# A change to a kernel

A Trainium2 kernel in raw Bass. Each change is traced through the code before it is run; then its result is given, and at the end why.

## The inputs

The reference program's inputs, by name, type and shape:

~~~text
x: float32 [16, 512, 128]
adj: float32 [512, 512]
L0_gnn_node_vec1: float32 [512, 10]
L0_gnn_node_vec2: float32 [10, 512]
L0_gnn_W: float32 [896, 128]
L0_gnn_b: float32 [128]
L1_gnn_W1: float32 [256, 128]
L1_gnn_b1: float32 [256]
L1_gnn_g1: float32 [256]
L1_gnn_be1: float32 [256]
L1_gnn_W2: float32 [128, 256]
L1_gnn_b2: float32 [128]
L1_gnn_g2: float32 [128]
L1_gnn_be2: float32 [128]
L2_gnn_Wg0: float32 [128, 128]
L2_gnn_bg0: float32 [128]
L2_gnn_Wg1: float32 [128, 128]
L2_gnn_bg1: float32 [128]
L2_gnn_Wih: float32 [4, 512, 128]
L2_gnn_Whh: float32 [4, 512, 128]
L2_gnn_bih: float32 [4, 512]
L2_gnn_bhh: float32 [4, 512]
L3_gnn_alpha_train: float32 [512]
L3_gnn_w: float32 [128, 128]
L3_gnn_d: float32 [128]
L3_gnn_fc_in_w: float32 [128, 128]
L3_gnn_fc_in_b: float32 [128]
~~~

## The kernel

This version passes the check below. Parts that the changes do not touch are left out, as marked.

~~~python
from contextlib import ExitStack
from math import comb
import concourse.bass as bass
from concourse import mybir
F32 = mybir.dt.float32
F32R = mybir.dt.float32r
ALU = mybir.AluOpType
ACT = mybir.ActivationFunctionType
AX_X = mybir.AxisListType.X
P = 128
B = 16
N = 512
D = 128
NT = N // P
HID = 256
HT = HID // P
SKIPS = 4
GB = 2
G = B // GB
STEPS = 8
DT = 1.0 / STEPS
EPS = 1e-5
# ... lines 23 to 26 left out
def need(eng, sem, value):
    if isinstance(value, int) and value <= 0:
        return
    eng.wait_ge(sem, value)
class Chain:
    def __init__(self, eng, sem):
        self.eng, self.sem, self.base, self.n = eng, sem, 0, 0
    def link(self, ins):
        self.n += 1
        ins.then_inc(self.sem, 1)
        self.eng.wait_ge(self.sem, self.base + self.n)
def f32(ap):
    return ap.bitcast(F32)
def program(nc, x_t, adj_n, adj_t, nv1_t, nv2, l0_w, l0_b, w1_t, bn1, w2_t, bn2, wg, bg0, bg1,
            wih_t, whh_t, bih, bhh, alpha, l3_w_t, l3_d, fc_w, fc_b, eye, out):
    o2_dram = nc.dram_tensor("o2_spill", (B, P, N), F32, kind="Internal").ap()
    x1_dram = nc.dram_tensor("x1_spill", (B, P, N), F32, kind="Internal").ap()
    x2_dram = nc.dram_tensor("x2_spill", (B, P, N), F32, kind="Internal").ap()
    with ExitStack() as whole:
        def sem(name):
            return whole.enter_context(nc.semaphore(name))
        def sb(name, shape, dt=F32):
            return whole.enter_context(nc.sbuf_tensor(name, shape, dt))
        exponent = whole.enter_context(nc.sbuf_tensor("exponent", [P, 8], F32))
        psum = whole.enter_context(nc.psum_tensor("psum", [P, 8, 512], F32))
        banks = [psum[:, i, :] for i in range(8)]
        ident = whole.enter_context(nc.sbuf_tensor("ident", [P, P], F32))
        scale2 = whole.enter_context(nc.sbuf_tensor("scale2", [P, 1], F32))
        shift2 = whole.enter_context(nc.sbuf_tensor("shift2", [P, 1], F32))
# ... lines 56 to 67 left out
        xt, x1 = sb("xt", [P, 2, N]), sb("x1", [P, 2, NT, D])
# ... lines 69 to 71 left out
        first_half(nc, sem, psum, banks, ident, exponent, scale2, shift2, x_t, adj_n, adj_t, nv1_t, nv2, l0_w, l0_b,
                   w1_t, bn1, w2_t, bn2, eye, wg, wih_t, whh_t, bih, bhh, adj_h, adj_l, wih_h, wih_l, whh_h, whh_l,
                   wg_h, wg_l, gate_bias, row_sums, x1_dram, o2_dram, raw, xt, x1, small, small_in, steps)
        second_half(nc, sem, psum, wg_parts, banks, ident, exponent, scale2, shift2, adj_h, adj_l, wih_h, wih_l, whh_h, whh_l,
                    wg_h, wg_l, gate_bias, row_sums, x1_dram, o2_dram, x2_dram, raw, xt, x1, small, steps, out)
class Roots:
    def __init__(self, asked, rooted, exponent):
        self.asked, self.rooted, self.exponent, self.base, self.n = asked, rooted, exponent, 0, 0
    def ask(self, dve, ins):
        self.n += 1
        ins.then_inc(self.asked, 1)
        dve.wait_ge(self.rooted, self.base + self.n)
    def answer(self, nc, pool, ap):
        self.n += 1
        pool.wait_ge(self.asked, self.base + self.n)
        nc.gpsimd.tensor_tensor(ap, ap, self.exponent[:, 0:ap.shape[-1]], ALU.pow).then_inc(self.rooted, 1)
def moments(nc, chain, stats, mv, tiles):
    even, odd = stats[:, 0:tiles, 0:3], stats[:, 0:tiles, 3:6]
    nc.vector.tensor_tensor(mv[:, 0, :], even[:, :, 1], odd[:, :, 1], ALU.add)
    nc.vector.tensor_tensor(mv[:, 1, :], even[:, :, 1], odd[:, :, 1], ALU.subtract)
    chain.link(nc.vector.tensor_tensor(mv[:, 2, :], even[:, :, 2], odd[:, :, 2], ALU.add))
    nc.vector.tensor_scalar(mv[:, 0, :], mv[:, 0, :], -0.5, None, ALU.mult)
    nc.vector.tensor_scalar(mv[:, 2, :], mv[:, 2, :], 1.0 / D, EPS, ALU.mult, ALU.add)
    chain.link(nc.vector.scalar_tensor_tensor(out=mv[:, 1, :], in0=mv[:, 1, :], scalar=0.25, in1=mv[:, 1, :],
                                              op0=ALU.mult, op1=ALU.mult))
class Norm:
    def __init__(self, sb, name, tiles):
        self.tiles = tiles
        self.stats, self.mv = sb(name + "_stats", [P, tiles, 6]), sb(name + "_mv", [P, 3, tiles])
        self.rstd, self.shift = sb(name + "_rstd", [P, tiles]), sb(name + "_shift", [P, tiles])
PAIRED = B // 2
# ... lines 103 to 107 left out
def first_half(nc, sem, psum, banks, ident, exponent, scale2, shift2, x_t, adj_n, adj_t, nv1_t, nv2, l0_w, l0_b,
               w1_t, bn1, w2_t, bn2, eye, wg, wih_t, whh_t, bih, bhh, adj_h, adj_l, wih_h, wih_l, whh_h, whh_l,
               wg_h, wg_l, gate_bias, row_sums, x1_dram, o2_dram, raw, xt, x1, small, small_in, steps):
    RANK = nv2.shape[0]
    with ExitStack() as ctx:
        def sb(name, shape, dt=F32):
            return ctx.enter_context(nc.sbuf_tensor(name, shape, dt))
# ... lines 115 to 120 left out
        x1h, x1l = (shared[:, 1, 2 * i:2 * i + 2, :].rearrange("p i (t d) -> p i t d", d=D) for i in range(2))
        ahat_h, ahat_l = shared[:, 2, :, :], shared[:, 3, :, :]
        w1h, w1l = sb("w1h", [P, HID], F32R), sb("w1l", [P, HID], F32R)
        w2 = sb("w2", [P, HT, D])
# ... lines 125 to 127 left out
        bn1s, bn2s = sb("bn1s", [P, 3, HT]), sb("bn2s", [P, 3])
# ... lines 129 to 135 left out
        z = sb("z", [P, HT, B, N])
# ... lines 137 to 145 left out
        zstats = sb("zstats", [P, HT, B, 6])
        stats, mv = sb("stats", [P, 2 * NT, 6]), sb("mv", [P, 3, 2 * NT])
        rstd, shift = sb("rstd", [P, 2 * NT]), sb("shift", [P, 2 * NT])
        zmv, sc1, sh1 = sb("zmv", [P, HT, 2]), sb("sc1", [P, HT]), sb("sh1", [P, HT])
        o2 = xt
        ostats, omv = sb("ostats", [P, B, 6]), sb("omv", [P, 2])
# ... lines 152 to 156 left out
        asked, rooted = sem("asked"), sem("rooted")
# ... lines 158 to 160 left out
        dve1, pe_setup = sem("dve1"), sem("pe_setup")
# ... lines 162 to 169 left out
        shift_ready = sem("shift_ready")
        x1_ready, x1_hi, x1_lo, x1_stored = sem("x1_ready"), sem("x1_hi"), sem("x1_lo"), [sem("x1_stored0"), sem("x1_stored1")]
        agg_done, agg_hi, agg_lo = sem("agg_done"), sem("agg_hi"), sem("agg_lo")
        z_done, z_kept, z_counted = sem("z_done"), sem("z_kept"), sem("z_counted")
        bn1_ready = sem("bn1_ready")
        r_ready, row_summed = sem("r_ready"), sem("row_summed")
        o2_done, o2_kept, o2_counted, o2_stored = sem("o2_done"), sem("o2_kept"), sem("o2_counted"), [sem("o2_stored0"), sem("o2_stored1")]
        k_alpha, rates_ready, cols_ready, k_bc, rates_spread, an_ready, at_ready = (
            sem(k) for k in ("k_alpha", "rates_ready", "cols_ready", "k_bc", "rates_spread", "an_ready", "at_ready"))
        nat_hi, nat_lo, at_hi, sums_spread = sem("nat_hi"), sem("nat_lo"), sem("at_hi"), sem("sums_spread")
# ... lines 180 to 185 stand in the diff
                + [(wg_h[:], wg_l[:], wgs[:])])
        def kept_in(q):
            return range(2 * (q - 2), 2 * (q - 1)) if 2 <= q < PAIRED else range(0)
        def scaled_block(t, k):
            first = 3 * (t % 2)
            if k < 2:
                return psum[:, first + 2, :].rearrange("p (i k d) -> p i k d", i=2, k=2)[:, :, k, :]
# ... lines 193 to 196 left out
        def stores_before(b, par):
            return 8 * (b - par)
        def phase_a(slot):
            for q in range(PAIRED + 2):
                slot(q, q < PAIRED, q + 1 < PAIRED, 1 <= q <= PAIRED, q >= 2)
        @block.sync
        def _(sp):
# ... lines 204 to 208 left out
            for dst, src in ((w1raw, w1_t), (w2[:], w2_t), (bn1s[:], bn1), (bn2s[:], bn2), (wgs[:], wg), (bihs[:], bih), (bhhs[:], bhh)):
                sp.dma_start(dst, src).then_inc(c_rest, 16)
            def slot(q, now, more, one, two):
                if more:
# ... lines 213 to 219 left out
                if one and now:
                    for i in range(2):
                        sp.wait_ge(x1_ready, 2 * q - 1 + i)
                        sp.dma_start(x1_dram[2 * q - 2 + i], x1[:, i, :, :].rearrange("p t d -> p (t d)")).then_inc(x1_stored[i], 16)
# ... lines 224 to 228 left out
            def spill(b, par):
                sp.wait_ge(o2_kept, b + 1)
                sp.dma_start(o2_dram[b], o2[:, par, :]).then_inc(o2_stored[par], 16)
            sp.wait_ge(kept_lo, len(KEPT))
            sp.dma_start(logits, adj_n).then_inc(c_an, 16)
            for b in range(B - 2):
                spill(b, b % 2)
            for par in range(2):
                sp.wait_ge(x1_stored[par], 16 * (B // 2 - 1))
                sp.wait_ge(o2_stored[par], 16 * (B // 2 - 1))
# ... lines 239 to 241 left out
        def _(pool):
            roots = Roots(asked, rooted, exponent)
            nc.gpsimd.memset(exponent[:], -0.5).then_inc(exponent_ready, 1)
            pool.wait_ge(exponent_ready, 1)
            def split_x(q, i):
                pool.wait_ge(xt_hi, 2 * q + i + 1)
                nc.gpsimd.tensor_tensor(xtl[:, i, :], xt[:, i, :], f32(xth[:, i, :]), ALU.subtract).then_inc(xt_lo, 1)
# ... lines 249 to 252 left out
            def split_x1(q, i):
                pool.wait_ge(x1_hi, 2 * q + i + 1)
                nc.gpsimd.tensor_tensor(x1l[:, i, :, :], x1[:, i, :, :], f32(x1h[:, i, :, :]), ALU.subtract).then_inc(x1_lo, 1)
            def low_ahat(t):
                pool.wait_ge(ahat_hi, t + 1)
                nc.gpsimd.tensor_tensor(ahat_l[:, t, :], ahat[:, t, :], f32(ahat_h[:, t, :]), ALU.subtract).then_inc(ahat_lo, 1)
            def low_w1():
                pool.wait_ge(w1_hi, 1)
                nc.gpsimd.tensor_tensor(w1l[:], w1raw, f32(w1h[:]), ALU.subtract).then_inc(w1_lo, 1)
            def low_kept(n):
# ... lines 263 to 270 stand in the diff
                    if kept:
                        low_kept(kept[t])
                    if now:
                        add_bias(q, t)
                    if q == 1:
                        low_ahat(2 + t)
                    elif one and q < PAIRED:
                        split_x1(q - 1, t)
                if q == 0:
                    roots.answer(nc, pool, dinv[:])
                if now:
                    add_bias(q, 2)
                if more:
# ... lines 284 to 289 stand in the diff
                    split_x(q + 1, 1)
                if q == 0:
                    low_ahat(0)
# ... lines 293 to 301 stand in the diff
                split_x(0, i)
            pool.wait_ge(c_adjt, 16)
            for t in range(NT):
                ins = nc.gpsimd.tensor_tensor(diag[:, t, :], tile(adjt[:, t, :], t), ident[:], ALU.mult)
            ins.then_inc(diag_ready, 1)
            pool.wait_ge(bias_ready, 1)
            phase_a(slot)
# ... lines 309 to 312 left out
            def less_identity():
                pool.wait_ge(c_an, 16)
                pool.wait_ge(kept_lo, len(KEPT))
                for t in range(NT):
                    nc.gpsimd.tensor_tensor(tile(at[:, t, :], t), tile(at[:, t, :], t), ident[:], ALU.subtract)
                    ins = nc.gpsimd.tensor_tensor(tile(an[:, t, :], t), tile(an[:, t, :], t), ident[:], ALU.subtract)
                ins.then_inc(an_ready, 1)
                pool.wait_ge(an_ready, 1)
            def scale_t(t):
                pool.wait_ge(rates_spread, 1)
                nc.gpsimd.tensor_tensor(at[:, t, :], at[:, t, :], rates_bc, ALU.mult).then_inc(at_ready, 1)
            def low_t(t):
                pool.wait_ge(at_hi, t + 1)
                nc.gpsimd.tensor_tensor(at_l[:, t, :], at[:, t, :], f32(at_h[:, t, :]), ALU.subtract)
# ... lines 327 to 334 stand in the diff
            pool.wait_ge(rates_ready, 1)
            spread_diagonal(1, rates)
            less_identity()
            for t in range(NT):
                scale_t(t)
            pool.wait_ge(rates_spread, 2)
            nc.gpsimd.tensor_scalar(sums_bc, rows_bc[:], -1.0, None, ALU.add).then_inc(sums_spread, 1)
# ... lines 342 to 350 left out
            roots.answer(nc, pool, scale2[:])
        @block.scalar
        def _(act):
# ... lines 354 to 357 left out
            def split_x(q, i):
                act.wait_ge(xt_loaded[i], 16 * (q + 1))
                need(act, prod_done, NT * q)
                nc.scalar.copy(xth[:, i, :], xt[:, i, :]).then_inc(xt_hi, 1)
            def relu_logits(t):
                act.wait_ge(pe_setup, t + 1)
                nc.scalar.activation(logits[:, t, :], banks[4 + t][:], ACT.Relu).then_inc(logits_ready, 1)
# ... lines 365 to 391 left out
            for i in range(2):
                ins = nc.scalar.copy(bias_rows[:, i, :], tile(banks[3][:], 0))
# ... lines 394 to 398 left out
                nc.scalar.activation(mix[:, q % 2, :, t, :], scaled_block(t, 1), ACT.Identity,
                                     scale=coef[:, 0, t:t + 1]).then_inc(scaled, 1)
            def spread_dinv():
                act.wait_ge(rooted, 1)
                for t in range(NT):
                    ins = nc.scalar.activation(diag[:, t, :], ident[:], ACT.Identity, scale=dinv[:, t:t + 1])
# ... lines 405 to 411 stand in the diff
                    k = NT * i + t
                    ins = nc.scalar.activation(x1[:, i, t, :], mix[:, q % 2, i, t, :], ACT.Identity,
                                               scale=rstd[:, k:k + 1], bias=shift[:, k:k + 1])
# ... lines 415 to 421 stand in the diff
                act.wait_ge(agg_done, 2 * q + i + 1)
                need(act, z_done, HT * (2 * q - 1 + i))
                nc.scalar.copy(aggh[:, i, :], AGG[i][:]).then_inc(agg_hi, 1)
            def keep_z(q, i):
                b = 2 * q + i
                for h in range(HT):
                    act.wait_ge(z_done, HT * b + h + 1)
                    if b == B - 1:
                        act.wait_ge(z_counted, B)
# ... lines 431 to 440 left out
            def split_kept(n):
                if n == NT:
                    act.wait_ge(c_again, 32)
                high, low, whole = KEPT[n]
                nc.scalar.copy(high, whole).then_inc(kept_hi, 1)
            def slot(q, now, more, one, two):
                if now:
                    scale_first(q, 0)
# ... lines 449 to 455 stand in the diff
                    sum_columns((2, 3))
                if q == 1:
# ... lines 458 to 466 stand in the diff
                    norm(q - 1, 1, range(NT))
                if now:
                    scale_first(q, 2)
                if two:
                    keep_z(q - 2, 1)
                if one and now:
                    split_x1(q - 1, 1)
                if now:
# ... lines 475 to 477 left out
                if more:
# ... lines 479 to 486 left out
                for n in kept_in(q):
# ... lines 488 to 492 left out
            act.wait_ge(kept_lo, len(KEPT))
            act.wait_ge(c_small, 16 * len(small))
            nc.scalar.activation(small["alphas"][:], small["alphas"][:], ACT.Sigmoid).then_inc(k_alpha, 1)
            act.wait_ge(bn1_ready, 1)
            def relu(b):
                for h in range(HT):
                    nc.scalar.activation(z[:, h, b, :], z[:, h, b, :], ACT.Relu,
                                         bias=sh1[:, h:h + 1], scale=sc1[:, h:h + 1]).then_inc(r_ready, 1)
            def keep_spread(v):
                act.wait_ge(k_bc, v + 1)
                if v == 0:
                    nc.scalar.copy(rows_bc[:], banks[2][:]).then_inc(rates_spread, 1)
                else:
                    nc.scalar.copy(rates_bc, banks[3][:]).then_inc(rates_spread, 1)
# ... lines 507 to 515 left out
            for b in range(B):
# ... lines 517 to 520 left out
        def _(dve):
            chain = Chain(dve, dve1)
            roots = Roots(asked, rooted, exponent)
# ... lines 524 to 528 left out
            def logits_max(t):
                dve.wait_ge(logits_ready, t + 1)
                chain.link(nc.vector.reduce_max(smax[:, 0, t:t + 1], logits[:, t, :], AX_X))
# ... lines 532 to 534 left out
            nc.vector.tensor_tensor(wmix_l[:], wmix, f32(wmix_h[:]), ALU.subtract).then_inc(weights_ready, 1)
# ... lines 536 to 539 left out
            chain.link(nc.vector.reduce_sum(coef[:, 0, 0:NT - 1], adjn[:, 0:NT - 1, :], AX_X))
# ... lines 541 to 544 left out
            chain.link(nc.vector.reciprocal(smax[:, 3, :], smax[:, 2, :]))
            chain.link(nc.vector.tensor_tensor(coef[:, 2, :], smax[:, 2, :], smax[:, 3, :], ALU.mult))
            chain.link(nc.vector.tensor_tensor(coef[:, 3, :], coef[:, 2, :], coef[:, 2, :], ALU.mult))
            def ask_dinv():
# ... lines 549 to 551 left out
                chain.link(nc.vector.tensor_tensor(deg[:, 2, :], coef[:, 0, :], deg[:, 0, :], ALU.add))
                chain.link(nc.vector.tensor_tensor(deg[:, 3, :], deg[:, 2, :], deg[:, 1, :], ALU.subtract))
                nc.vector.tensor_scalar(dinv[:], deg[:, 3, :], 1.0, None, ALU.add).then_inc(asked, 1)
            def scale_ahat(tiles):
                dve.wait_ge(dinv_spread, 1)
                dve.wait_ge(pe_setup, NT + 1)
                for t in tiles:
                    nc.vector.scalar_tensor_tensor(out=ahat[:, t, :], in0=adjt[:, t, :], scalar=dinv[:, t:t + 1],
                                                   in1=banks[7][:], op0=ALU.mult, op1=ALU.mult).then_inc(ahat_scaled, 1)
# ... lines 561 to 564 left out
            def combine(q, t):
                m = mix[:, q % 2, :, t, :]
                dve.wait_ge(scaled, NT * q + t + 1)
                for k in (2, 3, 4):
                    chain.link(nc.vector.scalar_tensor_tensor(out=m, in0=scaled_block(t, k), scalar=coef[:, k - 1, t:t + 1],
                                                              in1=m, op0=ALU.mult, op1=ALU.add))
                nc.vector.tensor_tensor(m, m, scaled_block(t, 0), ALU.add).then_inc(mixed, 1)
            def count_z(q, i):
                b = 2 * q + i
                for h in range(HT):
                    if b == B - 1:
                        dve.wait_ge(z_done, HT * b + h + 1)
                        ins = nc.vector.bn_stats(zstats[:, h, b, :], z_banks(q, i)[h][:])
                    else:
                        dve.wait_ge(z_kept, HT * b + h + 1)
                        ins = nc.vector.bn_stats(zstats[:, h, b, :], z[:, h, b, :])
                ins.then_inc(z_counted, 1)
            def count_mix(q, tiles):
                for t in tiles:
                    dve.wait_ge(biased, NT * q + t + 1)
                    for i in range(2):
                        ins = nc.vector.bn_stats(stats[:, NT * i + t, :], mix[:, q % 2, i, t, :])
                return ins
            def low_agg(q, i):
# ... lines 589 to 606 stand in the diff
                    combine(q, 1)
                if q == 0:
# ... lines 609 to 618 stand in the diff
                    combine(q, 2)
                if q == 1:
                    low_x1(0, 1)
                if now:
                    count_mix(q, (0, 1))
                    combine(q, 3)
                    count_mix(q, (2,))
# ... lines 626 to 629 left out
                if now:
                    need(dve, x1_ready, 2 * q)
                    chain.link(count_mix(q, (NT - 1,)))
                    moments(nc, chain, stats, mv, 2 * NT)
                    nc.vector.tensor_tensor(rstd[:], mv[:, 1, :], mv[:, 2, :], ALU.add).then_inc(asked, 1)
                if q == 0:
                    scale_ahat((2, 3))
                if two:
                    count_z(q - 2, 1)
# ... lines 639 to 661 stand in the diff
                                               op0=ALU.mult, op1=ALU.subtract).then_inc(nat_lo, 1)
            for b in range(B):
# ... lines 664 to 679 stand in the diff
        @block.tensor
        def _(pe):
            def keep_busy(times, bank):
                operand = wmix_h[:].rearrange("p k d -> p (k d)")
                for _ in range(times):
                    pe.matmul(banks[bank][:], wmix_h[:, 0, :], operand[:, 0:N], start=True, stop=True)
            pe.wait_ge(ones_ready, 1)
            for _ in range(4):
                pe.matmul(tile(banks[0][:], 0), ones[:], ones[:], start=True, stop=True)
            pe.wait_ge(c_nv, 32)
            for t in range(NT):
                pe.matmul(banks[4 + t][:], tile(nv1s, t), nv2s, start=True, stop=True).then_inc(pe_setup, 1)
            pe.wait_ge(c_w, 48)
            pe.matmul(tile(banks[3][:], 0), ones[0:1, :], bias0[:], start=True, stop=True).then_inc(bias_spread, 1)
            pe.wait_ge(weights_ready, 1)
            def products(q, t):
# ... lines 696 to 698 left out
                need(pe, mixed, NT * q + t - 1)
# ... lines 700 to 706 left out
            def hidden(q, i):
                if q >= PAIRED - 2:
                    pe.wait_ge(agg_lo, 2 * q + i + 1)
                    pe.wait_ge(mixed, NT * PAIRED)
                    pe.wait_ge(z_kept, HT * (2 * (q - 1) + i + 1))
                elif i == 0:
                    pe.wait_ge(agg_lo, 2 * q + 2)
                else:
                    pe.wait_ge(z_kept, HT * (2 * q + 1))
                for h in range(HT):
                    matmul3(pe, z_banks(q, i)[h][:], (tile(w1h[:], h), tile(w1l[:], h)), (aggh[:, i, :], aggl[:, i, :]),
                            True, True).then_inc(z_done, 1)
            def aggregate(q, i):
                pe.wait_ge(x1_lo, 2 * q + i + 1)
                if q < PAIRED - 1:
                    need(pe, z_kept, HT * 2 * q)
                else:
                    pe.wait_ge(agg_lo, 2 * q - 1 + i)
                for t in range(NT):
                    if q == 0 and i == 0:
                        pe.wait_ge(ahat_lo, t + 1)
                    mm = matmul3(pe, AGG[i][:], (x1h[:, i, t, :], x1l[:, i, t, :]), (ahat_h[:, t, :], ahat_l[:, t, :]),
                                 t == 0, t == NT - 1)
                mm.then_inc(agg_done, 1)
            def slot(q, now, more, one, two):
                if now:
# ... lines 733 to 736 left out
                if now:
                    products(q, 1)
                if q == 2:
                    pe.wait_ge(w1_lo, 1)
                if two:
                    hidden(q - 2, 0)
                if q == 1:
                    keep_busy(12, 6)
                if now:
# ... lines 746 to 753 stand in the diff
                    keep_busy(8, 7)
                    pe.wait_ge(dinv_spread, 1)
                    for t in range(NT):
                        mm = pe.matmul(tile(banks[7][:], t), ones[:], diag[:, t, :], start=True, stop=True)
                    mm.then_inc(pe_setup, 1)
                    keep_busy(8, 6)
                if one:
                    for i in range(2):
# ... lines 762 to 772 stand in the diff
                pe.matmul(banks[2 + v][:], ones[:], diags[v].rearrange("p t d -> p (t d)"), start=True, stop=True).then_inc(k_bc, 1)
            pe.wait_ge(z_kept, HT * B)
# ... lines 775 to 781 stand in the diff
BABY = 3
POWERS = [1, 2, 3]
KS = STEPS + 1
ROWS = 2 * BABY
def second_half(nc, sem, psum, wg_parts, banks, ident, exponent, scale2, shift2, adj_h, adj_l, wih_h, wih_l, whh_h, whh_l,
                wg_h, wg_l, gate_bias, row_sums, x1_dram, o2_dram, x2_dram, raw, o2_pair, x1_pair, small, steps, out):
    with ExitStack() as ctx:
        def sb(name, shape, dt=F32):
            return ctx.enter_context(nc.sbuf_tensor(name, shape, dt))
# ... lines 791 to 797 left out
        o2 = [o2_pair[:, (B - 1 - j) % 2, :] for j in range(GB)]
        x2 = [x1_pair[:, (B - 1 - j) % 2, :, :] for j in range(GB)]
# ... lines 800 to 811 left out
        with ExitStack() as early:
            def scratch(name, shape, dt=F32):
                return early.enter_context(nc.sbuf_tensor(name, shape, dt))
# ... lines 815 to 823 left out
        whole = raw[:].rearrange("p a t n -> p (a t n)")
        x3, y, z1 = (whole[:, i * NT * GB * D:(i + 1) * NT * GB * D] for i in range(3))
        x3 = x3.rearrange("p (j t d) -> p j t d", j=GB, t=NT)
        y, z1 = (ap.rearrange("p (t j d) -> p t j d", t=NT, j=GB) for ap in (y, z1))
        y_and_z1 = whole[:, NT * GB * D:3 * NT * GB * D].rearrange("p (k t j d) -> p t j k d", k=2, t=NT, j=GB)
# ... lines 829 to 841 left out
        def whole_state(g, j):
            return whole[:, (NT * GB + j * NT) * D:(NT * GB + (j + 1) * NT) * D] if g == 0 else gate[3 * j][:]
        def wide_first(n):
            return 2 * n if at_start(n) else 4
        def wide_tile(n, t):
            return banks[wide_first(n) + t // 2][:, (t % 2) * 2 * D:(t % 2 + 1) * 2 * D]
# ... lines 848 to 852 left out
        def product_banks(g, j):
            if isinstance(g, int) and g == G - 1:
                return banks[0:2] if j == 1 else banks[2:4]
# ... lines 856 to 899 left out
        FB = banks[4:6]
        UB = banks[6:8]
        HB = [banks[GATE_BANK[1]], FB[0]]
# ... lines 903 to 909 left out
        def halves(ap, half):
# ... lines 911 to 970 left out
        FILL_POOL = [[], ["x3split_0", "turn_0"], ["norm_0", "outsum", "x3sum_1"], [], [], ["x3split_1", "turn_1"], ["norm_1"], [], [], [],
                     ["whole", "x3first"]]
        FILL_SP = [["prep_1"], [], ["norm_0"], ["out_0"], ["ahead_0"], [], ["norm_1"], ["out_1"], ["x3load"], [], []]
        LSTM_NAMES = ("evens_h", "evens_l", "rest_h", "rest_l", "hturn", "whole", "x3load", "x3add", "x3first", "x3early")
        L3_NAMES = ("x3sum", "x3norm", "x3split", "x3low", "x3t", "power1a", "power1b", "power1", "power2", "coefs0",
                    "coefs1", "inner", "innersum", "innerlow", "hlate")
        FRONT_NAMES = ("prep", "turn", "norm", "gather0", "gather1", "weight0", "weight1", "input")
# ... lines 978 to 983 left out
        LAST_POOL = FILL_POOL[:10] + [["whole", "x3early_0", "x3early_1"]]
# ... lines 985 to 999 left out
        START_DVE = ["columns", "turn_0", "turn_1", "weff", "conv_bias", "first_0", "row_sum", "first_1", "gather0_0", "gather0_1", "weight0_0", "weight0_1",
# ... lines 1001 to 1013 left out
        ONCE_POOL = [[], ["turn_0"], ["norm_0"], [], [], ["turn_1"], ["norm_1"], [], [], [], ["whole", "x3first"]]
# ... lines 1015 to 1062 left out
        def _(sp):
            def backwards(n):
                return n * -1 + (B - 1)
            def prep(g, j):
# ... lines 1067 to 1069 left out
                sp.dma_start(o2[j], o2_dram[b]).then_inc(front_loaded[j], 16)
# ... lines 1071 to 1073 left out
            def norm(g, j):
                n = GB * g + j
                sp.wait_ge(x2_ready, n + 1)
                sp.dma_start(x2_dram[n], flat(x2[j])).then_inc(x2_stored[j], 16)
# ... lines 1078 to 1081 left out
            def out_half(g, half):
                tiles = slice(2 * half, 2 * half + 2)
# ... lines 1084 to 1098 left out
            run(None, {"prep": prep, "ahead": prep, "norm": norm, "out": out_piece, "outhalf": out_half, "x3load": x3load},
# ... lines 1100 to 1103 left out
        def _(pool):
            chain = Chain(pool, s["pool_links"])
            def root(norm, asked, shifted, count, tiles=None):
                pool.wait_ge(asked, count)
                tiles = tiles or slice(0, norm.tiles)
                even, odd = norm.stats[:, tiles, 0:3], norm.stats[:, tiles, 3:6]
                mean, gap, var = (norm.mv[:, i, tiles] for i in range(3))
                rstd = norm.rstd[:, tiles]
                nc.gpsimd.tensor_tensor(mean, even[:, :, 1], odd[:, :, 1], ALU.add)
                nc.gpsimd.tensor_tensor(gap, even[:, :, 1], odd[:, :, 1], ALU.subtract)
                chain.link(nc.gpsimd.tensor_tensor(var, even[:, :, 2], odd[:, :, 2], ALU.add))
                nc.gpsimd.tensor_scalar(mean, mean, -0.5, None, ALU.mult)
                nc.gpsimd.tensor_scalar(gap, gap, 0.5, None, ALU.mult)
                chain.link(nc.gpsimd.tensor_scalar(var, var, 1.0 / D, EPS, ALU.mult, ALU.add))
                chain.link(nc.gpsimd.tensor_tensor(gap, gap, gap, ALU.mult))
                chain.link(nc.gpsimd.tensor_tensor(rstd, gap, var, ALU.add))
                chain.link(nc.gpsimd.tensor_tensor(rstd, rstd, exponent[:, 0:rstd.shape[-1]], ALU.pow))
                nc.gpsimd.tensor_tensor(norm.shift[:, tiles], mean, rstd, ALU.mult).then_inc(shifted, 1)
            def power_of(norm, asked, shifted, count, tiles=None):
                pool.wait_ge(asked, count)
                tiles = tiles or slice(0, norm.tiles)
                rstd = norm.rstd[:, tiles]
                chain.link(nc.gpsimd.tensor_tensor(rstd, rstd, exponent[:, 0:rstd.shape[-1]], ALU.pow))
                nc.gpsimd.tensor_tensor(norm.shift[:, tiles], norm.mv[:, 0, tiles], rstd, ALU.mult).then_inc(shifted, 1)
            def turn(g, j):
                (power_of if g == 0 else root)(x2_norm[j], x2_asked, x2_shift, GB * g + j + 1)
            def norm(g, j):
                n = GB * g + j
                pool.wait_ge(x2_hi, n + 1)
                high, low = nodes(n)
                nc.gpsimd.tensor_tensor(low[:], x2[j], f32(high[:]), ALU.subtract).then_inc(x2_lo, 1)
            def x3sum(g, j):
                (power_of if g == G - 1 else root)(x3_norm[j], x3_asked, x3_shift, GB * g + j + 1)
            def x3split(g, j):
# ... lines 1138 to 1140 left out
                nc.gpsimd.tensor_tensor(low[:], x3[:, j, :, :], f32(high[:]), ALU.subtract).then_inc(x3_lo, 1)
# ... lines 1142 to 1148 left out
            def outsum(g, half=None):
                if half is None:
                    root(out_norm, out_asked, out_shift, g + 1)
                else:
                    power_of(out_norm, out_asked, out_shift, g + (2 - half), slice(2 * GB * half, 2 * GB * (half + 1)))
# ... lines 1154 to 1156 left out
            def split_e():
                pool.wait_ge(e_hi, 1)
                nc.gpsimd.tensor_tensor(e_l[:], e[:], f32(e_h[:]), ALU.subtract).then_inc(constants_ready, 1)
            run(None, {"split_e": split_e, "turn": turn, "norm": norm, "x3sum": x3sum, "x3first": lambda g: x3sum(g, 0), "x3early": x3sum, "x3split": x3split, "outsum": outsum,
                       "whole": whole_h, "clear": clear}, START_POOL, ONCE_POOL, NEXT_POOL, FILL_POOL, LAST_POOL, TAIL_POOL)
        @block.scalar
        def _(act):
            def cell_step(g, c):
                p, t, j, nw, n, before, first = shape_of(c)
                gate = buffers(c)
                need(act, cell_ready, CELLS * g + c)
                for i, q in enumerate(gates_of(c)):
# ... lines 1169 to 1171 left out
                    elif q != 0:
                        need(act, state_ready, CELLS * g + c)
                    nc.scalar.activation(gate[q][:, 0:n], banks[GATE_BANK[q]][:, 0:n], ACT.Tanh if q == 2 else ACT.Sigmoid,
# ... lines 1175 to 1197 left out
            def apply(norm, tiles, first=0):
                for t, ap in enumerate(tiles, first):
                    ins = nc.scalar.activation(ap, ap, ACT.Identity, scale=norm.rstd[:, t:t + 1], bias=norm.shift[:, t:t + 1])
                return ins
            def prep(g, j):
# ... lines 1203 to 1207 left out
                nc.scalar.activation(o2[j], o2[j], ACT.Identity, scale=scale2[:, 0:1], bias=shift2[:, 0:1]).then_inc(normed2, 1)
            def norm(g, j):
                n = GB * g + j
                act.wait_ge(x2_shift, n + 1)
                apply(x2_norm[j], [x2[j][:, t, :] for t in range(NT)]).then_inc(x2_ready, 1)
                act.wait_ge(x2_ready, n + 1)
                if not at_start(n):
                    act.wait_ge(gathered, 2 * n)
                nc.scalar.copy(nodes(n)[0][:], x2[j]).then_inc(x2_hi, 1)
# ... lines 1217 to 1226 left out
            def x3split(g, j):
                n = GB * g + j
                act.wait_ge(x3_ready, n + 1)
                if not at_end(g, j):
                    need(act, power_done[1 - j], BABY * (g + j))
                nc.scalar.copy(x3_parts(g, j)[0][:], x3[:, j, :, :]).then_inc(x3_hi, 1)
            def x3t(g, j):
                act.wait_ge(power_done[j], BABY * g + 1)
                if not at_end(g, j):
                    need(act, coef_done, NT * (GB * g + j))
# ... lines 1237 to 1246 left out
            def inner(g, half):
                need(act, giant_done, 2 * g)
                act.wait_ge(inner_summed, 2 * g + half + 1)
                nc.scalar.copy(halves(vh, half), halves(z1, half)).then_inc(inner_hi, 1)
# ... lines 1251 to 1289 left out
        def _(dve):
            chain = Chain(dve, links)
            def cell_step(g, c):
# ... lines 1293 to 1306 left out
                if t < p - 1:
                    nc.vector.tensor_tensor(st_h[:, 0:n], o[:, 0:n], tc[:, 0:n], ALU.mult).then_inc(state_hi, 1)
                    chain.link(nc.vector.tensor_tensor(whole_h[:, 0:n], o[:, 0:n], tc[:, 0:n], ALU.mult))
                    nc.vector.tensor_tensor(st_l[:, 0:n], whole_h[:, 0:n], f32(st_h[:, 0:n]), ALU.subtract).then_inc(state_ready, 1)
# ... lines 1311 to 1313 left out
                for (a, _), (b, dst_h) in zip(outputs(c, o, in1_h, in2_h), outputs(c, tc, in1_h, in2_h)):
                    ins = nc.vector.tensor_tensor(dst_h, a, b, ALU.mult)
                ins.then_inc(state_hi, 1)
                chain.link(nc.vector.tensor_tensor(whole_h[:, 0:n], o[:, 0:n], tc[:, 0:n], ALU.mult))
                for (a, dst_l), (_, dst_h) in zip(outputs(c, whole_h, in1_l, in2_l), outputs(c, whole_h, in1_h, in2_h)):
                    ins = nc.vector.tensor_tensor(dst_l, a, f32(dst_h), ALU.subtract)
                ins.then_inc(state_ready, 1)
            def stats_of(norm, tiles, asked, first=0):
                for i, ap in enumerate(tiles, first):
                    ins = nc.vector.bn_stats(norm.stats[:, i, :], ap)
                ins.then_inc(asked, 1)
            def spread_of(norm, tiles, asked, first=0):
# ... lines 1326 to 1328 left out
                columns = slice(first, first + len(tiles))
# ... lines 1330 to 1337 left out
                nc.vector.tensor_tensor(norm.rstd[:, columns], gap, var, ALU.add).then_inc(asked, 1)
# ... lines 1339 to 1345 left out
            def gather(g, j, conv):
# ... lines 1347 to 1349 left out
                nc.vector.tensor_tensor(low, FB[j][:], f32(high), ALU.subtract).then_inc(gat_lo, 1)
            def weight0(g, j):
# ... lines 1352 to 1359 left out
                nc.vector.scalar_tensor_tensor(out=flat(low[:]), in0=pre[:, j, :], scalar=0.0, in1=f32(flat(high[:])),
                                               op0=ALU.max, op1=ALU.subtract).then_inc(h1_lo, 1)
# ... lines 1362 to 1371 left out
            def x3t(g, j):
                dve.wait_ge(power_hi[j], BABY * g + 1)
                high, low = powers(g, j)
                nc.vector.tensor_tensor(low[0], product_banks(g, j)[j][:], f32(high[0]), ALU.subtract).then_inc(power_lo[j], 1)
            def power(g, j, k):
                dve.wait_ge(power_hi[j], BABY * g + k + 1)
                high, low = powers(g, j)
                nc.vector.tensor_tensor(low[k], product_banks(g, j)[(j + k) % 2][:], f32(high[k]), ALU.subtract).then_inc(power_lo[j], 1)
            def coefs(g, j, half):
# ... lines 1381 to 1384 left out
                for t in (2 * half, 2 * half + 1):
# ... lines 1386 to 1389 left out
                    nc.vector.tensor_tensor(gl[:, t, j, :], bank[:, 2 * D:3 * D], f32(gh[:, t, j, :]),
                                            ALU.subtract).then_inc(coef_lo, 1)
            def inner_sum(g, half):
                dve.wait_ge(coef_lo, NT * GB * (g + 1))
                dve.wait_ge(inner_done, 2 * g + half + 1)
                nc.vector.tensor_tensor(halves(z1, half), halves(z1, half), UB[half][:], ALU.add).then_inc(inner_summed, 1)
            def inner_low(g, half):
                dve.wait_ge(inner_hi, 2 * g + half + 1)
                nc.vector.tensor_tensor(halves(vl, half), halves(z1, half), f32(halves(vh, half)),
                                        ALU.subtract).then_inc(inner_lo, 1)
            def ysum(g, half):
                dve.wait_ge(giant_done, 2 * g + (2 - half))
                nc.vector.tensor_tensor(halves(y, half), halves(y, half), UB[half][:], ALU.add).then_inc(y_summed, 1)
            def x3low(g, j):
# ... lines 1404 to 1406 left out
                nc.vector.tensor_tensor(low[:], x3[:, j, :, :], f32(high[:]), ALU.subtract).then_inc(x3_lo, 1)
# ... lines 1408 to 1419 left out
            def layer_input(g, j):
                dve.wait_ge(h_hi, GB * g + j + 1)
                nc.vector.scalar_tensor_tensor(out=whole_rows(in1_l)[:, j, :], in0=pre[:, j, :], scalar=0.0, in1=f32(whole_rows(in1_h)[:, j, :]),
                                               op0=ALU.max, op1=ALU.subtract).then_inc(h_ready, 1)
# ... lines 1424 to 1433 left out
            def low(k, t):
                dve.wait_ge(p_hi, NT * k + t + 1)
                nc.vector.tensor_tensor(pow_l[k + 1][:, t, :], product_bank(k, t)[:], f32(pow_h[k + 1][:, t, :]),
                                        ALU.subtract).then_inc(p_lo, 1)
            def columns():
# ... lines 1439 to 1445 left out
            def row_sum():
# ... lines 1447 to 1455 left out
                nc.vector.tensor_tensor(vpad_l[:], vpad[:], f32(vpad_h[:]), ALU.subtract).then_inc(v_kept, 1)
# ... lines 1457 to 1480 left out
            def mix(j):
# ... lines 1482 to 1484 left out
                for k in range(STEPS - j):
                    ek = e[:, k % BABY, k // BABY, :]
                    factor = DT * comb(j + k, k) + (1.0 if j == 0 and k == 0 else 0.0)
                    ins = nc.vector.scalar_tensor_tensor(out=ek, in0=bp[:, j, :], scalar=factor, in1=ek,
# ... lines 1489 to 1509 left out
        def _(pe):
# ... lines 1511 to 1662 left out
            def weff():
                pe.wait_ge(lws_ready, 1)
                pe.matmul(tile(banks[0][:], 0), lws[:], lw[:], start=True, stop=True).then_inc(weff_done, 1)
# ... lines 1666 to 1773 left out
~~~

## The check

Each version is built for the chip and then run in the instruction-level simulator with its race detector on. The run must end, and the outputs must be finite and agree with the reference within bounds. A version can fail by a data race, a semaphore race, a deadlock, NaN or inf, wrong values, a read of memory that it has not written, or a refusal by the build. The simulator fills memory that was never written with NaN and refuses most reads of bytes that still belong to an earlier tile. The race detector takes semaphore waits and drains, with what follows from them, as order. Queue order serves between TensorE's matmuls and transposes, except in the row-tile case below; on another engine it does not order a compute instruction's write after an earlier compute instruction's read, whatever the distance. It also counts as data races, when nothing orders them, two engines on one PSUM bank and 32-partition quadrant, reads included; two matmuls from different row tiles of one tiling mode into one bank and quadrant; and two Pool instructions in which different Q7 cores both read or both write the same 16 partitions, the cores being counted from each operand's start partition. A wait on an engine's compute instruction covers its earlier compute instructions. Most reads of SBUF or PSUM bytes last written under another tensor's name are refused, padding included.

## Change 1, to the kernel above

~~~diff
--- before.py
+++ after.py
@@ -180,6 +180,8 @@
         AGG = banks[6:8]
         def z_banks(q, i):
             return banks[6:8] if q < PAIRED - 2 else banks[2 * i:2 * i + 2]
+        def o2_bank(b):
+            return banks[(0, 1, 5, 6)[b % 4]]
         KEPT = ([(adj_h[:, t, :], adj_l[:, t, :], adjt[:, t, :]) for t in range(NT)]
                 + [(wih_h[:, k, :], wih_l[:, k, :], adjn[:, k, :]) for k in range(SKIPS)]
                 + [(whh_h[:, k, :], whh_l[:, k, :], logits[:, k, :]) for k in range(SKIPS - 1)]
@@ -263,8 +265,13 @@
                 high, low, whole = KEPT[n]
                 pool.wait_ge(kept_hi, n + 1)
                 nc.gpsimd.tensor_tensor(low, whole, f32(high), ALU.subtract).then_inc(kept_lo, 1)
+            def root_of(batches, count):
+                columns = slice(NT * batches[0], NT * (batches[-1] + 1))
+                nc.gpsimd.tensor_tensor(rstd[:, columns], rstd[:, columns], exponent[:, 0:NT * len(batches)], ALU.pow).then_inc(rooted, 1)
+                pool.wait_ge(rooted, count)
+                nc.gpsimd.tensor_tensor(shift[:, columns], mv[:, 0, columns], rstd[:, columns], ALU.mult).then_inc(shift_ready, 1)
             def slot(q, now, more, one, two):
-                kept = kept_in(q - 1)
+                kept = kept_in(q - 1) if q < PAIRED else range(0)
                 if q == 1:
                     low_ahat(1)
                 for t in range(2):
@@ -284,6 +291,8 @@
                     split_x(q + 1, 0)
                 if q == 1:
                     split_x(q + 1, 1)
+                if q == PAIRED - 1:
+                    low_kept(len(KEPT) - 1)
                 if now:
                     add_bias(q, 3)
                 if more and q != 1:
@@ -293,9 +302,13 @@
                 if q == 1:
                     low_w1()
                 if now:
-                    roots.answer(nc, pool, rstd[:])
-                    pool.wait_ge(rooted, q + 2)
-                    nc.gpsimd.tensor_tensor(shift[:], mv[:, 0, :], rstd[:], ALU.mult).then_inc(shift_ready, 1)
+                    roots.n += 1
+                    pool.wait_ge(asked, roots.n)
+                    if more:
+                        root_of((0, 1), q + 2)
+                    else:
+                        root_of((0,), q + 2)
+                        root_of((1,), q + 3)
                 if q == PAIRED:
                     nc.gpsimd.tensor_tensor(gate_bias[:], bihs[:], bhhs[:], ALU.add)
             for i in range(2):
@@ -327,8 +340,9 @@
             def weigh_n(t):
                 pool.wait_ge(nat_lo, t + 1)
                 nc.gpsimd.tensor_tensor(an[:, t, :], an[:, t, :], sums_bc, ALU.mult)
-            pool.wait_ge(x1_ready, B)
+            pool.wait_ge(x1_lo, B)
             spread_diagonal(0, row_sums)
+            low_kept(len(KEPT) - 2)
             roots.answer(nc, pool, sc1[:])
             pool.wait_ge(k_alpha, 1)
             nc.gpsimd.tensor_scalar(rates[:], small["alphas"][:], DT * 0.5, None, ALU.mult).then_inc(rates_ready, 1)
@@ -405,7 +419,7 @@
                 ins.then_inc(dinv_spread, 1)
             def norm(q, i, tiles):
                 if 0 in tiles:
-                    act.wait_ge(shift_ready, q + 1)
+                    act.wait_ge(shift_ready, q + 1 if q < PAIRED - 1 else q + 2)
                     need(act, x1_stored[i], 16 * q)
                     need(act, x1_lo, 2 * q - 1 + i)
                 for t in tiles:
@@ -415,7 +429,7 @@
                 if NT - 1 in tiles:
                     ins.then_inc(x1_ready, 1)
             def split_x1(q, i):
-                act.wait_ge(x1_ready, B if q == PAIRED - 1 else 2 * q + i + 1)
+                act.wait_ge(x1_ready, min(2 * q + i + 1, B - 1))
                 need(act, agg_done, 2 * q - 1 + i)
                 nc.scalar.copy(x1h[:, i, :, :], x1[:, i, :, :]).then_inc(x1_hi, 1)
             def split_agg(q, i):
@@ -449,7 +463,7 @@
                 if q == 0:
                     sum_columns((0, 1))
                 if one and q > 1:
-                    norm(q - 1, 0, range(NT))
+                    norm(q - 1, 0 if now else 1, range(NT))
                 if now:
                     scale_first(q, 1)
                 if q == 0:
@@ -458,9 +472,7 @@
                     norm(0, 0, range(NT))
                     split_ahat((2, 3))
                 if one:
-                    split_x1(q - 1, 0)
-                if q == PAIRED:
-                    split_x1(q - 1, 1)
+                    split_x1(q - 1, 0 if now else 1)
                 if two:
                     keep_z(q - 2, 0)
                 if one and now:
@@ -589,18 +601,27 @@
                 dve.wait_ge(agg_hi, 2 * q + i + 1)
                 nc.vector.tensor_tensor(aggl[:, i, :], AGG[i][:], f32(aggh[:, i, :]), ALU.subtract).then_inc(agg_lo, 1)
             def norm_last():
-                q, i = PAIRED - 1, 1
+                q, i = PAIRED - 1, 0
                 dve.wait_ge(shift_ready, q + 1)
                 dve.wait_ge(x1_stored[i], 16 * q)
-                dve.wait_ge(x1_lo, 2 * q)
+                dve.wait_ge(x1_lo, 2 * q - 1)
                 for t in range(NT):
                     k = NT * i + t
                     ins = nc.vector.tensor_scalar(x1[:, i, t, :], mix[:, q % 2, i, t, :], rstd[:, k:k + 1], shift[:, k:k + 1],
                                                   ALU.mult, ALU.add)
-                ins.then_inc(x1_ready, 1)
+                chain.link(ins)
+                dve.wait_ge(agg_done, 2 * q - 1)
+                chain.link(nc.vector.tensor_copy(x1h[:, i, :, :], x1[:, i, :, :]))
+                nc.vector.tensor_tensor(x1l[:, i, :, :], x1[:, i, :, :], f32(x1h[:, i, :, :]), ALU.subtract).then_inc(x1_lo, 1)
             def low_x1(q, i):
-                dve.wait_ge(x1_hi, 2 * q + i + 1)
+                dve.wait_ge(x1_hi, 2 * q + i + 1 if q < PAIRED - 1 else B - 1)
                 nc.vector.tensor_tensor(x1l[:, i, :, :], x1[:, i, :, :], f32(x1h[:, i, :, :]), ALU.subtract).then_inc(x1_lo, 1)
+            def gather_stats(each, whole, n):
+                chain.link(nc.vector.bn_aggr(whole, each[:, 0:n, :].rearrange("p b s -> p (b s)")))
+                halves = each[:, n - 1, :].rearrange("p (e s) -> p e s", s=3)
+                nc.vector.tensor_copy(halves[:, :, 1], whole[:, 0:1].broadcast_to([P, 2]))
+                nc.vector.memset(halves[:, :, 0], n * N / 2.0)
+                chain.link(nc.vector.tensor_scalar(halves[:, :, 2], whole[:, 1:2].broadcast_to([P, 2]), n * N / 2.0, None, ALU.mult))
             def slot(q, now, more, one, two):
                 if now:
                     combine(q, 0)
@@ -609,10 +630,12 @@
                     ask_dinv()
                 if q == PAIRED:
                     norm_last()
-                    for i in range(2):
-                        low_x1(PAIRED - 1, i)
+                    low_x1(PAIRED - 1, 1)
                 if two:
                     count_z(q - 2, 0)
+                if q == PAIRED:
+                    for h in range(HT):
+                        gather_stats(zstats[:, h, :, :], zmv[:, h, :], 2 * q - 3)
                 if q == 1:
                     low_x1(0, 0)
                 if now:
@@ -639,23 +662,24 @@
                 if one:
                     low_agg(q - 1, 1)
             phase_a(slot)
-            roots.base, roots.n = PAIRED + 1, 0
             dve.wait_ge(z_counted, B)
             for h in range(HT):
-                ins = nc.vector.bn_aggr(zmv[:, h, :], zstats[:, h, :, :].rearrange("p b s -> p (b s)"))
+                ins = nc.vector.bn_aggr(zmv[:, h, :], zstats[:, h, B - 4:B, :].rearrange("p b s -> p (b s)"))
             chain.link(ins)
-            nc.vector.tensor_tensor(sh1[:], zmv[:, :, 0], bn1s[:, 0, :], ALU.add)
-            roots.ask(dve, nc.vector.tensor_scalar(sc1[:], zmv[:, :, 1], EPS, None, ALU.add))
-            nc.vector.tensor_tensor(sh1[:], bn1s[:, 0, :], sh1[:], ALU.subtract)
+            nc.vector.tensor_scalar(sc1[:], zmv[:, :, 1], EPS, None, ALU.add).then_inc(asked, 1)
+            chain.link(nc.vector.tensor_tensor(sh1[:], zmv[:, :, 0], bn1s[:, 0, :], ALU.add))
+            chain.link(nc.vector.tensor_tensor(sh1[:], bn1s[:, 0, :], sh1[:], ALU.subtract))
+            dve.wait_ge(rooted, PAIRED + 3)
             chain.link(nc.vector.tensor_tensor(sc1[:], sc1[:], bn1s[:, 1, :], ALU.mult))
-            chain.link(nc.vector.tensor_tensor(sh1[:], sh1[:], sc1[:], ALU.mult))
-            nc.vector.tensor_tensor(sh1[:], sh1[:], bn1s[:, 2, :], ALU.add).then_inc(bn1_ready, 1)
+            for h in range(HT):
+                ins = nc.vector.tensor_scalar(sh1[:, h:h + 1], sh1[:, h:h + 1], sc1[:, h:h + 1], bn1s[:, 2, h:h + 1], ALU.mult, ALU.add)
+            ins.then_inc(bn1_ready, 1)
             def keep_o2(b, par):
                 dve.wait_ge(o2_done, b + 1)
                 need(dve, o2_stored[par], stores_before(b, par))
                 if b < B - 1:
-                    nc.vector.tensor_copy(o2[:, par, :], banks[par][:]).then_inc(o2_kept, 1)
-                nc.vector.bn_stats(ostats[:, b, :], banks[par][:]).then_inc(o2_counted, 1)
+                    nc.vector.tensor_copy(o2[:, par, :], o2_bank(b)[:]).then_inc(o2_kept, 1)
+                nc.vector.bn_stats(ostats[:, b, :], o2_bank(b)[:]).then_inc(o2_counted, 1)
             def low_n(t):
                 dve.wait_ge(nat_hi, t + 1)
                 nc.vector.scalar_tensor_tensor(out=nat_l[:, t, :], in0=an[:, t, :], scalar=rates[:, t:t + 1], in1=f32(nat_h[:, t, :]),
@@ -664,16 +688,18 @@
                 keep_o2(b, b % 2)
                 if b in (5, 7, 9, 11):
                     low_n((b - 5) // 2)
+                if b == B - 4:
+                    dve.wait_ge(o2_counted, b + 1)
+                    gather_stats(ostats, omv[:], b + 1)
             dve.wait_ge(o2_counted, B)
-            chain.link(nc.vector.bn_aggr(omv[:], ostats[:].rearrange("p b s -> p (b s)")))
-            nc.vector.tensor_tensor(shift2[:], omv[:, 0:1], bn2s[:, 0:1], ALU.add)
+            chain.link(nc.vector.bn_aggr(omv[:], ostats[:, B - 4:B, :].rearrange("p b s -> p (b s)")))
             nc.vector.tensor_scalar(scale2[:], omv[:, 1:2], EPS, None, ALU.add).then_inc(asked, 1)
-            nc.vector.tensor_copy(o2[:, (B - 1) % 2, :], banks[(B - 1) % 2][:]).then_inc(o2_kept, 1)
-            dve.wait_ge(rooted, PAIRED + 3)
-            nc.vector.tensor_tensor(shift2[:], bn2s[:, 0:1], shift2[:], ALU.subtract)
+            chain.link(nc.vector.tensor_tensor(shift2[:], omv[:, 0:1], bn2s[:, 0:1], ALU.add))
+            chain.link(nc.vector.tensor_tensor(shift2[:], bn2s[:, 0:1], shift2[:], ALU.subtract))
+            nc.vector.tensor_copy(o2[:, (B - 1) % 2, :], o2_bank(B - 1)[:]).then_inc(o2_kept, 1)
+            dve.wait_ge(rooted, PAIRED + 4)
             chain.link(nc.vector.tensor_tensor(scale2[:], scale2[:], bn2s[:, 1:2], ALU.mult))
-            chain.link(nc.vector.tensor_tensor(shift2[:], shift2[:], scale2[:], ALU.mult))
-            chain.link(nc.vector.tensor_tensor(shift2[:], shift2[:], bn2s[:, 2:3], ALU.add))
+            chain.link(nc.vector.tensor_scalar(shift2[:], shift2[:], scale2[:, 0:1], bn2s[:, 2:3], ALU.mult, ALU.add))
             dve.wait_ge(o2_kept, B)
             last = o2[:, (B - 1) % 2, :]
             nc.vector.tensor_scalar(last, last, scale2[:, 0:1], shift2[:, 0:1], ALU.mult, ALU.add)
@@ -746,8 +772,6 @@
                     products(q, 2)
                 if two:
                     hidden(q - 2, 1)
-                if q == PAIRED:
-                    keep_busy(4, 4)
                 if now:
                     products(q, 3)
                 if q == 0:
@@ -762,11 +786,11 @@
                         aggregate(q - 1, i)
             phase_a(slot)
             keep_busy(12, 4)
-            def second(b, par):
-                need(pe, o2_counted, b - 1)
+            def second(b):
+                need(pe, o2_counted, b - 3)
                 for h in range(HT):
                     pe.wait_ge(r_ready, HT * b + h + 1)
-                    mm = pe.matmul(banks[par][:], w2[:, h, :], z[:, h, b, :], start=(h == 0), stop=(h == HT - 1))
+                    mm = pe.matmul(o2_bank(b)[:], w2[:, h, :], z[:, h, b, :], start=(h == 0), stop=(h == HT - 1))
                 mm.then_inc(o2_done, 1)
             def spread_column(v):
                 pe.wait_ge(cols_ready, v + 1)
@@ -775,7 +799,7 @@
             pe.wait_ge(z_counted, B)
             spread_column(0)
             for b in range(B):
-                second(b, b % 2)
+                second(b)
                 if b == 1:
                     spread_column(1)
             keep_busy(12, 4)
~~~

### Trace

1. Hunks in order.
- `o2_bank(b)`: new map to PSUM banks 0, 1, 5, 6 by `b % 4`.
- Pool `root_of`: pow on `rstd` columns, then `shift`; raises `rooted` and `shift_ready`. `kept` is empty at q = 8.
- Pool slot 7 gains `low_kept(11)`. The tail of the slot splits the last root in two.
- After the phase, Pool waits `x1_lo` instead of `x1_ready` and runs `low_kept(10)`.
- ACT `norm`, `split_x1` and slot: at q = 8 only i = 1 is handled.
- DVE `norm_last` takes i = 0 and also writes `x1h`, `x1l`. `low_x1` has a new count. `gather_stats` is new.
- DVE slot 8: one `low_x1`, and `gather_stats` on `zstats`/`zmv`.
- DVE tails: `bn_aggr` over entries 12..15; `sc1`, `sh1`, `scale2`, `shift2` reordered; `rooted` targets 11 and 12; `keep_o2` reads `o2_bank`.
- PE: `keep_busy(4, 4)` dropped; `second(b)` waits `o2_counted` b - 3 and writes `o2_bank(b)`.

2. Root counts. Pool raises `rooted` to 1 for `dinv`. Slots q = 0..6 raise it to q + 2, so 8 after slot 6. Slot 7 raises it to 9 and 10, and its waits are q + 2 = 9 and q + 3 = 10. `asked` is 1 for `dinv`, then 9 after slot 7, which matches `roots.n` = 9. `sc1` takes `asked` 10 and `rooted` 11, and DVE waits `PAIRED + 3` = 11. `scale2` takes 11 and 12, and DVE waits 12. These agree.

3. `shift_ready` is 7 after slot 6, then 8 (columns 0:4) and 9 (columns 4:8). `norm_last` waits q + 1 = 8 and reads k = 0..3. ACT's `norm(7, 1)` waits q + 2 = 9 and reads k = 4..7. While DVE reads columns 0..3, Pool's second pow writes columns 4..7, which are other bytes.

4. x1 counts. `x1_ready` comes from ACT only: 14 through pair 6, then 15 for (7,1). `split_x1(7, 1)` waits min(16, 15) = 15. SP waits at most 2·7 - 1 + 1 = 14, and the DVE `need` asks at most 14. `x1_hi` is 14, then 15, and `low_x1(7, 1)` waits B - 1 = 15. `x1_lo` is 2 (DVE) + 12 (Pool) + 2 (DVE) = 16, so the Pool wait for B is reachable.

5. Can DVE's new `x1_lo` increment stand in for Pool's 14th? `norm_last` waits `x1_lo` only to 13, and PE's `aggregate(6, 1)` waits for 14. However, `dve.wait_ge(shift_ready, q + 1)` needs a Pool compute instruction issued after `split_x1(6, 1)` in slot 7, and a wait on an engine's compute instruction covers its earlier compute instructions. The 14th is therefore in before DVE adds its own. No semaphore race here.

6. New writes of `norm_last`. `x1[:, 0]` was last read by the store (`x1_stored[0]` 112, seven stores), by ACT's copy and by Pool's split (13th `x1_lo`). `x1h[:, 0]` and `x1l[:, 0]` were last read by `aggregate(6, 0)`, which is `agg_done` 13 = 2q - 1. The four x1 writes are linked before the copy, and the copy is linked before the subtract. The copy rounds fp32 into F32R on VectorE, an SBUF write of the kind DVE already makes for `st_h`. Sound.

7. Does `low_kept(11)` before `add_bias(7, 3)` close a cycle? It needs `kept_hi` 12, from ACT at `kept_in(7)` = 10, 11. The printed ACT work of slot 7 needs products (PE waits `mixed` up to 30), `shift_ready` 7, and z and agg results of pairs 5 and 6. None of these needs `biased` 32. Lines 479 to 486 are left out, but no printed line closes a loop. `low_kept(10)` brings `kept_lo` to 12 afterwards.

8. PSUM for `second`. Before b = 0, PE has waited `z_kept` 32 and `z_counted` 16, so banks 0 and 1 are read out. Bank 5 held products, and `hidden` waited `mixed` 32. Bank 6 held AGG, and `agg_lo` 15 was waited in `hidden(7, 0)`. Reuse: b = 4 waits `o2_counted` 1, so batch 0 has left bank 0; b = 15 waits 12, so batch 11 has left bank 6. The copy of each batch but the last precedes its `bn_stats` on DVE, and the last copy reads bank 6 while `keep_busy` uses bank 4. `spread_column` uses 2 and 3. No collision.

9. Values of `gather_stats`. The existing `moments` takes field 1 as the mean and the sum of fields 2 over D as the variance, so field 2 is count times variance. The new record puts the mean in both halves, count 13·512/2 = 3328 in each, and variance times 3328. `bn_aggr` over entries 12..15 then stands for 13 + 3 = 16 batches. This is right provided the aggregate weights by count; the Trainium skill does not say how it does. For z, 2q - 3 = 13 at q = 8, after `count_z(6, 0)` has made batch 12. The indices fit.

10. Ordering of those reads. For `ostats`, the loop has `dve.wait_ge(o2_counted, b + 1)` at b = 12 before `gather_stats`, so entry 12 has landed. What plays that part for `zstats`? Slot 8 issues on DVE:
- wait `z_kept` 25, `bn_stats(zstats[:, 0, 12, :], ...)` with no increment;
- wait `z_kept` 26, `bn_stats(zstats[:, 1, 12, :], ...)`, then `z_counted` +1 (to 13);
- `bn_aggr(zmv[:, 0, :], zstats[:, 0, 0:13, :])`.

There is no `dve.wait_ge(z_counted, 13)` between the last two. The chain waits of `norm_last` and `low_x1` come before `count_z(6, 0)`, so they cover batches up to 11 only. The `z_kept` waits are met by ACT's copies, which do not depend on these `bn_stats`. The link on `bn_aggr` waits after the read, not before it.

11. Could the intervening `bn_stats` of h = 1 serve as order? The Trainium skill's VectorE page warns that the drain does not make a same-engine read after write safe, and reports that one intervening op removed the stale read when measured. The check, however, takes semaphore waits and drains as order, with queue order good for TensorE. A silicon measurement supplies neither. For h = 1, the link inside the first `gather_stats` covers the write of `zstats[:, 1, 12]`, so only h = 0 is exposed.

12. Inside `gather_stats`, the overwrite of entry n - 1 follows the linked `bn_aggr`. The three writes hit different fields, and the final link covers them all. The last `bn_aggr` follows `wait_ge(z_counted, B)`.

13. Tails. The `sh1` add and subtract are each linked. `sc1` is multiplied after `rooted` 11 and linked before it serves as a scalar. The two-column loop reads `bn1s[:, 2, h:h + 1]`, fp32 like `sc1`. `shift2` uses the linked `scale2`. Nothing is open.

14. Weighing. Counts, banks and values hold. The one access nothing orders is the read of `zstats[:, 0, 12, :]` by `bn_aggr` in DVE slot 8, after its unwaited `bn_stats`; the program order is the same on every schedule. Some doubt remains over whether the detector lets the op between them count. The forecast is a data race on `zstats`.

Verdict before the run: it fails with a data race (chance of passing: 25 in 100).

### Result

The version failed with a data race.

~~~text
RaceCondition: Single-core race (core 0)
READ(zstats) without proper synchronization with prior op WRITE(zstats) which is DVE instruction #327, but this READ is only synchronized with DVE instructions through #324.
Prior Instruction I-1531 : DVE BNStats wait:S[z_kept]>=25 out=[dt.float32@zstats_set+72:[[192, 128], [1, 6]]] in=[dt.float32@z_set+6144:[[16384, 128], [1, 512]]] 
Current Instruction I-1534 : DVE BNStatsAggregate out=[dt.float32@zmv_set:[[4, 128], [1, 2]]] in=[dt.float32@zstats_set:[[192, 128], [1, 78]]]  update:S[dve1]++1
~~~

## Trying a fix

Step 10 found this fault: #327 is its `bn_stats` on `zstats[:, 0, 12, :]`, I-1534 the `bn_aggr` at h = 0, covered only through #324. The repair is a wait for `z_counted` 13 before the first `gather_stats`; `ostats` already has its counterpart.

~~~diff
--- before.py
+++ after.py
@@ -635,4 +635,5 @@
                     count_z(q - 2, 0)
                 if q == PAIRED:
+                    dve.wait_ge(z_counted, 2 * q - 3)
                     for h in range(HT):
                         gather_stats(zstats[:, h, :, :], zmv[:, h, :], 2 * q - 3)
~~~

`count_z` raises `z_counted` once per batch, so it reaches 13 after batch 12. A wait on the h = 1 `bn_stats` covers the earlier h = 0 one, which orders both `bn_aggr` reads and the later overwrites of entry 12. The awaited increment is already issued on the same engine, so no cycle arises. What remains is a fault hidden behind this one: the value of the merged record, or a left-out line. Chance of passing: 87 in 100.

The patched version passed the check.

The patched version passes, in the simulator only, with values that agree with the reference. The added wait cures the fault: it puts a completed `z_counted` 13 ahead of both aggregates. It also makes the first aggregate wait for the h = 1 `bn_stats` of batch 12, whose output that aggregate does not read, because the increment sits on that later instruction. No part of the change is undone.

## Why change 1 failed

The stated check decides the case: queue order serves only TensorE, so a VectorE read of bytes that VectorE wrote needs a wait or a drain between them. The VectorE page of the Trainium skill also says that the pipeline flush after each VectorE op, which it calls DRAIN, does not make such a read safe; that flush is not an explicit drain instruction.

Before the change, `bn_aggr` read `zstats` only after the phase, behind `dve.wait_ge(z_counted, B)`. The change placed an earlier reader inside slot 8 without a wait of that kind.

Chip: for the named pair the h = 1 `bn_stats` intervenes, and the page measured that one intervening op removes the stale read. Harm is therefore unclear (not run).

The trace in hindsight. The forecast was right, and steps 10 and 11 decided it. One detail of step 10 is false: `low_x1` has no chain wait. It waits on `x1_hi`, which ACT raises, and its own instruction is not linked. DVE's last wait on itself before the pair is the link on the `tensor_copy` in `norm_last`, #324 in the message, with the two subtracts #325 and #326 after it. The conclusion of the step stands.

The result settles the doubt of step 14: the detector does not let the intervening op count as order. The patched version answers the doubt of step 9 in the simulator, since the 3328-count records stay and the values agree within the bounds. Step 9 describes `moments` incompletely: the variance there also takes a quarter of the squared difference of the two means. The merged record holds one mean in both halves, so that term is zero in it and the reading of field 2 holds. It also bears out step 7, which rested partly on left-out ACT lines, because `low_kept(11)` remains there and the run ends. No second fault showed.

To carry over. When a new consumer reads what an earlier instruction of the same engine wrote, on an engine other than TensorE, look for a wait that covers that write, or a drain, before the consumer's first read; a link on the consumer itself comes too late.
